# A change to a kernel

A Trainium2 kernel in raw Bass. Each change is traced through the code before it is run; then its result is given, and at the end why.

## The inputs

From the reference program:

~~~python
kernel_name = 'mk_xattn_seq_d4_seqx_r4_e2b37e'
~~~

The reference program's inputs, by name, type and shape:

~~~text
x: float32 [2, 1024, 256]
ctx_1024: float32 [2, 77, 256]
itok_BxS_0_255: int32 [2, 1024]
mask_Bx1x1xS2_if1: int32 [2, 1, 1, 77]
L0_xattn_w_qkv: float32 [256, 768]
L0_xattn_b_qkv: float32 [768]
L0_xattn_w_ckv: float32 [256, 512]
L0_xattn_b_ckv: float32 [512]
L0_xattn_g1: float32 [256]
L0_xattn_be1: float32 [256]
L0_xattn_g2: float32 [256]
L0_xattn_be2: float32 [256]
L0_xattn_gf: float32 [256]
L0_xattn_bf: float32 [256]
L0_xattn_w1: float32 [256, 1024]
L0_xattn_b1: float32 [1024]
L0_xattn_w2: float32 [1024, 256]
L0_xattn_b2: float32 [256]
L1_xattn_Wq: float32 [3, 256, 256]
L1_xattn_bq: float32 [3, 256]
L1_xattn_Wk: float32 [3, 256, 256]
L1_xattn_bk: float32 [3, 256]
L1_xattn_Wv: float32 [3, 256, 256]
L1_xattn_bv: float32 [3, 256]
L1_xattn_gamma: float32 [3, 256]
L1_xattn_beta: float32 [3, 256]
L1_xattn_Wff: float32 [3, 256, 256]
L1_xattn_bff: float32 [3, 256]
L2_xattn_gamma_q: float32 [256]
L2_xattn_gamma_kv: float32 [256]
L2_xattn_Wq: float32 [256, 256]
L2_xattn_Wk: float32 [256, 256]
L2_xattn_Wv: float32 [256, 256]
L2_xattn_Wo: float32 [256, 256]
L3_xattn_wv: float32 [16, 16]
L3_xattn_wk: float32 [16, 16]
L3_xattn_wq: float32 [16, 16]
L3_xattn_w_out: float32 [256, 256]
L3_xattn_b_out: float32 [256]
L3_xattn_g1: float32 [256]
L3_xattn_beta1: float32 [256]
L3_xattn_w_ff1: float32 [256, 1024]
L3_xattn_b_ff1: float32 [1024]
L3_xattn_w_ff2: float32 [1024, 256]
L3_xattn_b_ff2: float32 [256]
L3_xattn_g2: float32 [256]
L3_xattn_beta2: float32 [256]
~~~

## The kernel

This version passes the check below. Parts that the changes do not touch are left out, as marked.

~~~python
from contextlib import ExitStack
import concourse.bass as bass
from concourse import mybir
F32 = mybir.dt.float32
F32R = mybir.dt.float32r
BF16 = mybir.dt.bfloat16
I32 = mybir.dt.int32
ALU = mybir.AluOpType
ACT = mybir.ActivationFunctionType
AX = mybir.AxisListType
ds = bass.ds
B, T, D, F, SC = 2, 1024, 256, 1024, 77
P = 128
TOK = B * T
NT = TOK // P
TB = T // P
CH = 512
# ... lines 18 to 24 left out
NCOLS = 60
MASKED = -1.0e37
NEG1 = -4294967296.0
NEG3_ROUND = -9.972771014849226e+19
LOWEST = -3.0e38
Q_RUNS = [(0, 3), (0, 2), (0, 1)]
# ... lines 31 to 37 stand in the diff
         self.out) = s
class NormSems:
    def __init__(self, s):
        self.step, self.var_ready, self.std_ready, self.scale_ready, self.normed, self.weighted, self.finished = s
class TurnSems:
    def __init__(self, s):
        self.turned, self.taken = s
class SquareSems:
    def __init__(self, s):
        self.product2, self.taken2 = s
class FeedForwardSems:
    def __init__(self, s):
        self.hid_product, self.hid_ready, self.hid_used, self.added = s
class KeyMaskSems:
    def __init__(self, s):
        self.row_ready, self.turned, self.row_cast, self.stored, self.spread = s
class ProjectSems:
    def __init__(self, s):
        self.product, self.evacuated, self.split, self.step, self.v_product, self.v_taken, self.v_ready = s[0:7]
        self.stored, self.v_stored, self.first_part = s[7:11], s[11:15], s[15]
# ... lines 58 to 67 stand in the diff
class ValueItem:
    def __init__(self, mms, p, row, g, dst):
        self.mms, self.p, self.row, self.g, self.dst = mms, p, row, g, dst
class KeyTile:
    def __init__(self, c, kind, j, diag, q0, first, last, index):
        self.c, self.kind, self.j, self.diag, self.q0 = c, kind, j, diag, q0
        self.first, self.last, self.index = first, last, index
class Attention:
# ... lines 76 to 84 stand in the diff
def build(nc, a, out):
    with ExitStack() as ctx:
        program(nc, ctx, a, out)
def program(nc, ctx, a, out):
    def sb(name, shape, dt=F32):
        return ctx.enter_context(nc.sbuf_tensor(name, shape, dt))
    def lasting(prefix, n):
        return [ctx.enter_context(nc.semaphore(f"{prefix}_{i}")) for i in range(n)]
    sets = [[ctx.enter_context(nc.semaphore(f"set{r}_{i}")) for i in range(SEMAPHORES)] for r in range(3)]
    taken = {}
    def sems(stage, kind, count):
        n = taken.get(stage, 0)
        taken[stage] = n + count
        assert taken[stage] <= SEMAPHORES
        return kind(sets[stage % 3][n:n + count])
# ... lines 100 to 102 left out
    Y = sb("y_tok", [P, NT * D])
# ... lines 104 to 132 left out
    MP = sb("neg_max_parts", [32, 3, 3, P], BF16)
    MPR = sb("neg_max_parts_r", [16, 3, 2, P], F32R)
# ... lines 135 to 144 left out
    PS = ctx.enter_context(nc.psum_tensor("banks", [P, 8, CH], F32))
# ... lines 146 to 149 left out
    PB = XT[:, :].rearrange("p (s r h n) -> p s r h n", s=2, r=2, h=2)
# ... lines 151 to 168 left out
    def need(e, sem, value):
        if not (isinstance(value, int) and value <= 0):
            e.wait_ge(sem, value)
# ... lines 172 to 179 left out
    def row(R, names, name):
        return R[:, names.index(name), :]
    ld = LoadSems(lasting("load", 11))
# ... lines 183 to 201 left out
    def load_block3(e):
# ... lines 203 to 205 left out
        e.wait_ge(ld.cleared, 1)
# ... lines 207 to 237 left out
    def ln(stage):
        return sems(stage, NormSems, 7)
# ... lines 240 to 243 left out
    def ln_vector(e, s, src, mode, eps, add=None, weighted=None):
        def statistics(c):
# ... lines 246 to 260 left out
            elif mode == "unbiased":
                e.tensor_scalar(VE[:, v], var, D / (D - 1.0), None, ALU.mult).then_inc(s.var_ready, 1)
            else:
                e.tensor_scalar(VE[:, v], var, eps, None, ALU.add).then_inc(s.var_ready, 1)
        def scales(c):
# ... lines 266 to 275 left out
            e.scalar_tensor_tensor(NB[:, v], MV[:, v, 0], -1.0, RS[:, v], ALU.mult, ALU.mult).then_inc(s.scale_ready, 1)
# ... lines 277 to 289 left out
    def ln_gpsimd(e, s, z, g, dst):
        for c in range(NC):
            e.wait_ge(s.normed, c + 1)
            e.tensor_tensor(four(dst, c), four(z, c), wide(g), ALU.mult).then_inc(s.weighted, 1)
    def ln_scalar(e, s, src, dst, mode, tn=None, cols=None):
# ... lines 295 to 307 left out
    def ctx_rms_vector(e, s, g, eps):
# ... lines 309 to 321 left out
        for b in range(B):
            e.scalar_tensor_tensor(CTXN[0:SC, b, :], CTXN[0:SC, b, :], RS[0:SC, b:b + 1], g[0:SC, :],
                                   ALU.mult, ALU.mult).then_inc(s.normed, 1)
# ... lines 325 to 327 left out
    def turn_chunk(e, s, c, src, ready=None):
# ... lines 329 to 344 left out
    def turn_tensor(e, s, src, ready=None):
# ... lines 346 to 350 left out
    def turn_square_tensor(e, tn, sq, w, src, ready=None):
# ... lines 352 to 359 left out
    def turn_ctx_tensor(e, s, src, ready=None, value=1):
# ... lines 361 to 375 left out
    VT = [SCR[:, :], OT[:, :], VS[:, 1, P:P + CH], VS[:, 1, P + CH:P + 2 * CH]]
    def part(parts, it, i, k):
# ... lines 378 to 388 left out
    def project_tensor(e, s, sections):
        for is_feature, it, i in in_order(sections):
# ... lines 391 to 395 left out
            else:
                need(e, s.v_taken, i - 3)
                for sl, mms in it.mms:
                    for j, (l, r) in enumerate(mms):
                        m = e.matmul(PS[0:it.p, 4 + i % 4, sl], l, r, start=(j == 0), stop=(j == len(mms) - 1))
                m.then_inc(s.v_product, 1)
    def project_scalar(e, s, sections, parts):
        for is_feature, it, i in in_order(sections):
# ... lines 404 to 406 left out
            need(e, s.split, i - 1)
            e.activation(RBUF[:, i % 2, 0:it.n], PS[:, i % 4, 0:it.n], it.func, bias=it.bias).then_inc(s.evacuated, 1)
            if i >= 4:
                e.wait_ge(s.stored[i % 4], 16 * (i // 4))
            e.activation(part(parts, it, i, 0), PS[:, i % 4, 0:it.n], it.func, bias=it.bias).then_inc(s.first_part, 1)
    def project_vector(e, s, sections, parts, relu):
# ... lines 413 to 418 left out
        vw = 32 if parts == 3 else 64
        hv = D // (16 if parts == 3 else 64)
        if parts == 3:
# ... lines 422 to 424 left out
        def value(v, i):
# ... lines 426 to 428 left out
            dst = VT[i % 4][0:v.p, 0:hv * vw].rearrange("p (h w) -> p h w", w=vw)[:, :, 0:D // hv]
            src = PS[0:v.p, 4 + i % 4, 0:D].rearrange("p (h w) -> p h w", h=hv)
            if v.row is None:
                e.tensor_copy(dst, src).then_inc(s.v_taken, 1)
            else:
                r = v.row[0:v.p, :].rearrange("p (h w) -> p h w", h=hv)
                e.tensor_tensor(dst, src, r, ALU.add).then_inc(s.v_taken, 1)
            if relu:
                e.wait_ge(s.v_taken, i + 1)
                e.tensor_scalar(dst, dst, 0.0, None, ALU.max).then_inc(s.v_ready, 1)
        for is_feature, it, i in in_order(sections):
# ... lines 440 to 444 left out
            p1 = part(parts, it, i, 0)
            if parts == 3:
                p2, p3 = (part(parts, it, i, k) for k in (1, 2))
                step(e.tensor_tensor(r, r, p1, ALU.subtract))
                step(e.tensor_copy(p2, r))
                e.tensor_tensor(p3, r, p2, ALU.subtract).then_inc(s.split, 1)
            else:
                e.tensor_tensor(part(parts, it, i, 1), r, p1.bitcast(F32), ALU.subtract).then_inc(s.split, 1)
    def project_sync(e, s, sections, parts, relu, A):
        def stored_after(feat, val):
            for u in range(4):
                need(e, s.stored[u], 16 * ((feat + 3 - u) // 4))
            for u in range(4):
                need(e, s.v_stored[u], 16 * ((val + 3 - u) // 4))
# ... lines 459 to 464 left out
        def load(k, upto):
            if pieces[k] == 0:
                stored_after(*loads[k][2:])
                if k == 0:
                    e.wait_ge(A.s.cleared, 1)
            while pieces[k] < upto:
                loads[k][1](e, A, pieces[k])
                pieces[k] += 1
        for number, (is_feature, it, i) in enumerate(in_order(sections)):
            if is_feature:
                e.wait_ge(s.split, i + 1)
                src = P3[:, i % 4] if parts == 3 else P2[i % 4].bitcast(F32)
                e.dma_start(it.dst, src[:, :, 0:it.n]).then_inc(s.stored[i % 4], 16)
                nf += 1
            else:
                e.wait_ge(s.v_ready if relu else s.v_taken, i + 1)
                e.dma_start(it.dst, VT[i % 4][0:it.p, 0:it.g * 128].rearrange("p (g w) -> p g w", g=it.g))\
                    .then_inc(s.v_stored[i % 4], 16)
                nv += 1
            for k, x in enumerate(loads):
                if number + 1 >= x[0] and pieces[k] < LOAD_PIECES:
                    load(k, pieces[k] + 1)
        for k in range(len(loads)):
            if pieces[k] < LOAD_PIECES:
                load(k, LOAD_PIECES)
        stored_after(nf, nv)
    def project(stage):
        return sems(stage, ProjectSems, 16)
    def q_items(b, w, off, dst, bias, func, diag=False):
        its = []
        for half in range(T // CH):
            c = b * (T // CH) + half
            for m in range(KT):
# ... lines 498 to 501 left out
                its.append(FeatureItem(
                    mms=mms, n=CH, func=func, bias=0.0 if bias is None else COL[:, bias + m:bias + m + 1],
                    reverse=dst is k3_dst, dst=dst(b, m)[:, :, half * CH:(half + 1) * CH]))
        return its
    def c_items(w, off, dst, bias, func, diag=False):
        its = []
        for m in range(KT):
# ... lines 509 to 512 left out
            its.append(FeatureItem(
                mms=mms, n=B * SC, func=func, bias=0.0 if bias is None else COL[:, bias + m:bias + m + 1],
                reverse=dst is c3_dst, dst=dst(m)))
# ... lines 516 to 522 left out
    def v_items(b, w, off, rowv, dst, ngroup, tile0):
        its = []
        for t in range(b * TB, (b + 1) * TB):
            mms = [(XTF[:, k, t * P:(t + 1) * P], w[:, k, off:off + D]) for k in range(KT)]
            its.append(ValueItem(mms=[(slice(0, D), mms)], p=P, row=rowv, g=ngroup,
                                       dst=dst[b, :, :, t % TB + tile0, :].rearrange("g p w -> p g w")))
        return its
    def vc_items(w, off, rowv, dst, ngroup, diag=False):
        its = []
        for b in range(B):
            lhs = [CTXT[:, k, b * SC:(b + 1) * SC] for k in range(KT)]
            if diag:
                mms = [(slice(k * P, (k + 1) * P), [(lhs[k], w)]) for k in range(KT)]
            else:
                mms = [(slice(0, D), [(lhs[k], w[:, k, off:off + D]) for k in range(KT)])]
# ... lines 538 to 550 stand in the diff
        A.loop = self_keys and not masked
        A.ahead = 1 if self_keys else 2
        A.pairs = A.nh // 2
        A.tiles = []
# ... lines 555 to 560 stand in the diff
                                               first=i == 0, last=i == len(keys) - 1, index=len(A.tiles)))
        A.nt = len(A.tiles)
        A.nt0 = sum(t.c == 0 for t in A.tiles)
        A.steps = A.nt * A.pairs
        A.chunks = []
        if ctx_keys and not window:
            n, size = A.nh * TB, 5 if self_keys else 6
            A.chunks += [("ctx", i, min(size, n - i), 0) for i in range(0, n, size)]
        if self_keys:
            A.chunks += [("self", h, i, half) for h in range(A.nh) for i in range(TB) for half in range(2)
                         if not causal or i * P >= half * CH]
# ... lines 572 to 580 stand in the diff
            A.loads = 4
        A.first_loads = (4 if dh == 16 else 7) * (not self_keys)
        A.constants_kept = constants_kept
        return A
    def order(A, r):
        def products(dg):
            return [("A", dg, i) for i in range(len(A.chunks))]
        m = [("M", 1, 0)] * (not A.window)
# ... lines 589 to 592 left out
        o = [[] for _ in range(A.nt + 1)]
        late = int(A.sums)
# ... lines 595 to 600 left out
        start = 3 if A.self and A.dh == 64 else 0
        span = A.nt + 1 if A.ahead == 2 else A.nt - 4 if A.dh == 16 else A.nt - 2
# ... lines 603 to 605 left out
        o[min(A.nt0 + 1, A.nt)].insert(0, ("C", 0, 0))
        o[min(A.nt0 + 2, A.nt)] += [(w, 0, 0) for w in A.outs]
# ... lines 608 to 610 left out
    def numbered(A, i, r):
        def count(k):
            return sum(x[0] != "C" for items in A.work[k + 1] for x in items)
        first = sum(count(k) for k in range(-1, r))
        turn = sum(count(k + 1) for k in range(A.turn)) if A.loop else 0
        assert turn % 2 == 0
        n, res = 0, []
        for items in A.work[r + 1]:
            row = []
            for w, dg, k in items:
                row.append((w, dg, k, i * turn + (first + n), 6 + (first + n) % 2))
# ... lines 622 to 624 left out
    def each_step(A, e, run):
        run(0, -1)
        run(0, 0)
        if A.loop:
            with e.Fori(0, (A.n - 2) // A.turn) as i:
                for r in range(A.turn):
                    run(i, r + 1)
        else:
            for r in range(1, A.n - 1):
                run(0, r)
        run(0, A.n - 1)
        run(0, A.n)
    def loaded_value(A, i, k):
        return (i + (k // A.slots + 1)) * (16 * A.loads) + 16 * A.first_loads * (slot_of(A, k) == 0)
    def slot_of(A, k):
        return k % A.slots
# ... lines 641 to 643 left out
    def slot16(A, u):
        if A.self:
            at = u * (2048 + 2 * (P + T))
            q, k = STK1[:, at:at + 2048], STK1[:, at + 2048:at + 2048 + 2 * (P + T)]
        else:
            q, k = STK1[:, (u + 1) * 2048:(u + 2) * 2048], STK1[:, 0:2048]
        return q.bitcast(BF16).rearrange("p (h n) -> p h n", h=4), \
            k.bitcast(BF16).rearrange("p (h n) -> p h n", h=4 if A.self else 32)
    def slot64(A, u):
        if A.self:
            return [STK1[:, u * 8192 + 2048 * i:u * 8192 + 2048 * (i + 1)].rearrange("p (h n) -> p h n", h=2)
                    for i in range(4)]
        q = [STK1[:, u * 4096 + 2048 * i:u * 4096 + 2048 * (i + 1)] for i in range(2)]
        return [x.rearrange("p (h n) -> p h n", h=2) for x in q] + \
            [STK1[:, 12288 + 1024 * i:12288 + 1024 * (i + 1)].rearrange("p (h n) -> p h n", h=8) for i in range(2)]
    def head_of_k(A, g, h):
        if A.self:
            return h
        return g * A.nh + h if A.dh == 64 else (4 * (g % 2) + h) * 2 * B + g // 2 % 2 * B + g // 4
    def slot_v(A, g, u):
        return V_SLOTS[u] if A.self else VS1[:, g * P:(g + 1) * P]
    def load_group(e, A, g, u, pieces=(0, 1, 2, 3)):
        sem = A.s.loaded[u]
        if A.dh == 16:
            q, k = slot16(A, u)
            row = 0
            for piece, ((q0, q1), (k0, k1)) in enumerate(zip(Q_RUNS, K_RUNS)):
                sl = slice(row, row + 16 * (q1 - q0))
                row = sl.stop
                if piece not in pieces:
                    continue
                def rows(parts, a, b):
                    return parts[g // 2, a:b, :, 4 * (g % 2):4 * (g % 2) + 4, :].rearrange("k d h n -> (k d) h n")
                context = C3[k0:k1, :, 4 * (g % 2):4 * (g % 2) + 4, g // 2 % 2, g // 4].rearrange("k d h n -> (k d) h n")
                e.dma_start(q[sl, :, :], rows(Q3, q0, q1)).then_inc(sem, 16)
                if A.self:
                    e.dma_start(k[sl, :, P:P + T], rows(K3, k0, k1)).then_inc(sem, 16)
                    e.dma_start(k[sl, :, 0:SC], context).then_inc(sem, 16)
            if A.self and 3 in pieces:
                v = V16.rearrange("b g p t w -> (b g p) (t w)")
                e.dma_start(V_SLOTS[u][:, 128:1152], v[g * P:(g + 1) * P, 128:1152]).then_inc(sem, 16)
                e.dma_start(V_SLOTS[u][0:SC, 0:128], v[g * P:g * P + SC, 0:128]).then_inc(sem, 16)
        else:
            qa, qb, ka, kb = (x.bitcast(F32) for x in slot64(A, u))
            def rows(parts, part):
                return parts[part, g * P:(g + 1) * P, :].rearrange("(h d) n -> d h n", h=2)
            loads = [(0, qa[0:64], rows(Q2, 0)), (1, qa[64:P], rows(Q2, 1)), (2, qb[0:64], rows(Q2, 0))]
            if A.self:
                loads += [(0, ka[0:64], rows(K2, 0)), (1, ka[64:P], rows(K2, 0)), (2, kb[0:64], rows(K2, 1)),
                          (3, VS[:, u, 0:1024], V64.rearrange("b g p t w -> (b g) p (t w)")[g])]
            for piece, dst, src in loads:
                if piece in pieces:
                    e.dma_start(dst, src).then_inc(A.s.loaded[u + 2] if A.self and piece >= 2 else sem, 16)
    def load_context(e, A, piece):
        sem = A.s.loaded[0]
        if piece == 3:
            V = V16 if A.dh == 16 else V64
            e.dma_start(VS1[0:SC, 0:A.n * P].rearrange("p (g w) -> p g w", g=A.n),
                        V.rearrange("b g p t w -> p (b g) t w")[0:SC, :, 0, :]).then_inc(sem, 16)
        elif A.dh == 16:
            k = slot16(A, 0)[1]
# ... lines 705 to 708 left out
        else:
            ka, kb = (x.bitcast(F32) for x in slot64(A, 0)[2:])
            dst, part = [(ka[0:64], 0), (ka[64:P], 0), (kb[0:64], 1)][piece]
            for b in range(B):
                e.dma_start(dst[:, 4 * b:4 * b + 4, 0:SC],
                            C2[part, :, b].rearrange("(h d) n -> d h n", d=64)).then_inc(sem, 16)
    LOAD_PIECES = 4
    def load_first(e, A, piece):
# ... lines 717 to 727 stand in the diff
    def clear_slots(e, A):
        s = A.s
        if A.ctx:
            for u in range(A.slots if A.self else 1):
                fill(e, V_SLOTS[u][:, 0:P] if A.self else VS1[:, 0:A.n * P], 0.0)
        for u in range(0 if A.constants_kept else A.slots):
            if A.dh == 16:
                if A.self or u == 0:
                    k = slot16(A, u)[1]
                    fill(e, k[:, :, 0:P], 0.0)
                    fill(e, k[K16:K16 + M_ROWS, :, 0:SC], 1.0)
                if A.self:
                    fill(e, k[K16:K16 + M_ROWS, :, P:P + T], 1.0)
            else:
                qa, qb, ka, kb = (x.bitcast(F32) for x in slot64(A, u))
                fill(e, qb[64:96, :, :], 0.0)
                if A.self or u == 0:
                    if A.ctx:
                        fill(e, ka[:, :, :], 0.0)
                        fill(e, kb[0:64, :, :], 0.0)
                    fill(e, kb[64:96, :, :], 0.0)
                    fill(e, kb[64:66, :, 0:T if A.self else SC], 1.0)
# ... lines 750 to 758 stand in the diff
                if t.first:
                    if r > 0:
                        e.wait_ge(s.denominated, 2 * r + t.c - 1)
                    e.tensor_scalar(total, p, 1.0, None, ALU.mult)
                else:
                    e.tensor_tensor(total, total, p, ALU.add)
# ... lines 765 to 794 stand in the diff
            need(e, s.chunk_free, n - 1)
            if w == "A":
                v = slot_of(A, r + dg)
                if k == 0:
                    e.wait_ge(s.loaded[v], loaded_value(A, i, r + dg))
                kind, h, qt, half = A.chunks[k]
                q, keys = slot16(A, v) if A.dh == 16 else slot64(A, v)[0::2]
                rows = K16 if A.dh == 16 else P
                if kind == "ctx":
                    wide = SC if A.dh == 16 else SC + 1
                    for j in range(qt):
                        hj, tj = divmod(h + j, TB)
                        add_mask = A.masked and A.dh == 16
                        o = PS[:, bank, j * 80:j * 80 + wide]
                        m = e.matmul(o, q[0:rows, hj, tj * P:(tj + 1) * P],
                                     keys[0:rows, head_of_k(A, r + dg, hj), 0:wide], start=True, stop=not add_mask, skip_group_check=True)
# ... lines 811 to 814 left out
                else:
                    wide = min(CH, (qt + 1) * P - half * CH) if A.causal else CH
                    diag = A.causal and qt // 4 == half
                    k0 = half * CH + (P if A.dh == 16 else 0)
                    m = e.matmul(PS[:, bank, 0:wide], q[0:rows, h, qt * P:(qt + 1) * P], keys[0:rows, h, k0:k0 + wide],
                                 start=True, stop=not diag, skip_group_check=True)
                    if diag:
                        m = e.matmul(PS[:, bank, wide - P:wide], IDB[:, :], CM_S[:, :], start=False, stop=True,
                                     skip_group_check=True)
            elif w == "M":
                e.wait_ge(s.max_ready, i * A.turn + (r + dg + 1))
                m = e.transpose(PS[0:A.nh * TB, bank, 0:P], MX[:, 0:A.nh * TB], ID[:, :])
            else:
                e.wait_ge(s.copied, (i * A.turn + (r + dg)) * 2 + (k + 1))
                rows = OT[:, :] if w == "E" else OD[:, :]
                p = P if w == "E" else 64
                for j in range(4):
                    m = e.transpose(PS[:, bank, j * p:(j + 1) * p], rows[:, j * P:(j + 1) * P], ID[0:p, 0:p])
            m.then_inc(s.chunk_ready, 1)
        def scores(t, pair, i, r):
            st = t.index * A.pairs + pair
            need(e, s.gated if A.window else s.p_ready, (i * A.turn + r) * A.steps + (st - 1))
            for hh in range(2):
                h, bank = 2 * pair + hh, 2 * (st % 2) + hh
                o = PS[:, bank, 0:CH - t.q0]
                qs = slice(t.c * CH + t.q0, (t.c + 1) * CH)
                if A.dh == 16:
                    q, k = slot16(A, slot_of(A, r))
                    rows = K16 + M_ROWS * (not A.window)
# ... lines 844 to 846 left out
                    if t.diag:
                        m = e.matmul(PS[:, bank, 0:P], IDB[:, :], CM_T[:, :], start=False, stop=True, skip_group_check=True)
                else:
                    qa, qb, ka, kb = slot64(A, slot_of(A, r))
# ... lines 851 to 855 left out
        def with_v(t, part, i, r):
            if part == 0:
                e.wait_ge(s.p_ready, (i * A.turn + r) * A.steps + (t.index + 1) * A.pairs)
                if t.first:
                    need(e, s.copied, (i * A.turn + r - 1) * 2 + (t.c + 1) if A.dh == 16 else (i * A.turn + r) * 2 + t.c)
            bank = 4 + t.c if A.dh == 16 else 4
            w = P // A.nh
            vt = t.j + (1 if t.kind == "self" and A.dh == 16 else 0)
            V = slot_v(A, r, slot_of(A, r))[:, vt * P:(vt + 1) * P].rearrange("p (h w) -> p h w", h=A.nh)
            for h in range(part * A.pairs, (part + 1) * A.pairs):
                m = e.matmul(PS[w * h:w * (h + 1), bank, t.q0:CH], V[:, h, :],
                             PB[:, t.index % 2, h // 2, h % 2, 0:CH - t.q0], start=t.first, stop=t.last,
                             skip_group_check=True)
                if A.dh == 64 and A.ctx:
                    m = e.matmul(PS[32 * h:32 * (h + 1), 5, :], ONESC[:, :], PB[:, t.index % 2, 0, h, :],
                                 start=t.first, stop=t.last, skip_group_check=True)
            if part == 1:
                m.then_inc(s.pv_tile, 1)
        def denominators(g, c):
            e.wait_ge(s.summed, 2 * g + c + 1)
            need(e, s.copied, 2 * g + c)
            for h in range(2):
                m = e.matmul(PS[32 * h:32 * (h + 1), 5, :], ONES[:, :], PSUMS[:, c, h, :], start=True, stop=True,
                             skip_group_check=True)
            m.then_inc(s.denominated, 1)
        def run(i, r):
            work = numbered(A, i, r)
            if A.window and 0 <= r < A.n:
                e.wait_ge(s.loaded[slot_of(A, r)], loaded_value(A, i, r))
            if r == A.n and A.sums:
                denominators(r - 1, 1)
            if r in (-1, A.n):
                for x in work[0]:
                    if x[0] != "C":
                        chunk(*x, i, r)
                return
# ... lines 892 to 898 stand in the diff
                pieces = []
                if idx < A.nt:
                    pieces += [(scores, A.tiles[idx], k) for k in range(A.pairs)]
                if idx > 0:
                    pieces += [(with_v, A.tiles[idx - 1], k) for k in range(2)]
                chunks = [x for x in work[idx] if x[0] != "C"]
                done = 0
                for k, (piece, t, part) in enumerate(pieces):
                    piece(t, part, i, r)
                    upto = (k + 1) * len(chunks) // len(pieces)
                    for x in chunks[done:upto]:
                        chunk(*x, i, r)
                    done = upto
        each_step(A, e, run)
    def attention_scalar(e, A):
        s = A.s
        def run(i, r):
            if r in (-1, A.n):
                return
            g = i * A.turn + r
            for t in A.tiles:
                for pair in range(A.pairs):
                    st = t.index * A.pairs + pair
                    e.wait_ge(s.gated if A.window else s.s_ready, g * A.steps + (st + 1))
                    need(e, s.pv_tile, g * A.nt + (t.index - 1))
                    if A.sums:
                        need(e, s.tile_summed, g * A.nt + (t.index - 1))
                    dst = PB[:, t.index % 2, pair, :, 0:CH - t.q0]
                    if A.window:
                        e.activation(dst, dst, ACT.Square, scale=A.scale).then_inc(s.p_ready, 1)
                    else:
                        bias = 0.0
                        if A.masked:
                            b = g // (A.n // B)
                            col = b if t.kind == "ctx" else b * TB + t.j
                            bias = KB[:, col:col + 1]
                        e.activation(dst, PS[:, 2 * (st % 2):2 * (st % 2) + 2, 0:CH - t.q0], ACT.Exp, scale=A.scale,
                                     bias=bias).then_inc(s.p_ready, 1)
        each_step(A, e, run)
    def attention_vector(e, A):
# ... lines 939 to 943 left out
        def gate(t, r, g):
            st = t.index * A.pairs + r
            e.wait_ge(s.s_ready, g * A.steps + (st + 1))
            need(e, s.pv_tile, g * A.nt + (t.index - 1))
            win = MB[:, ds(g // (A.n // B) * T + t.c * CH, CH)].unsqueeze(1).broadcast_to([P, 2, CH])
            e.scalar_tensor_tensor(PB[:, t.index % 2, r, :, :], PS[:, 2 * (st % 2):2 * (st % 2) + 2, :], 0.0, win,
                                   ALU.max, ALU.mult).then_inc(s.gated, 1)
        def part_of_max(i, n, bank, g):
            kind, h, qt, half = A.chunks[i]
            if A.masked and A.dh == 64:
                need(e, s.chunk_free, n - 1)
            scratch = (SCR[:, :], WA[:, 5248:5248 + CH])[i % 2]
            if kind == "ctx":
                src = PS[:, bank, 0:qt * 80].rearrange("p (j n) -> p j n", j=qt)[:, :, 0:SC]
                if A.masked and A.dh == 64:
                    m = MB[:, ds(g // (A.n // B) * SC, SC)].unsqueeze(1).broadcast_to([P, qt, SC])
                    tmp = scratch[:, 0:qt * SC].rearrange("p (j n) -> p j n", j=qt)
                    e.tensor_tensor(tmp, src, m, ALU.add)
                    e.drain()
                    src = tmp
                e.tensor_reduce(maxf[:, h:h + qt, 2], src, AX.X, ALU.max).then_inc(s.chunk_free, 1)
            elif A.masked:
                k0 = g // (A.n // B) * T + half * CH
                e.tensor_tensor_reduce(scratch, PS[:, bank, :], MB[:, k0:k0 + CH], 1.0, LOWEST, ALU.add, ALU.max,
                                       maxp[:, h, qt, half:half + 1]).then_inc(s.chunk_free, 1)
            else:
                wide = min(CH, (qt + 1) * P - half * CH)
                e.tensor_reduce(maxp[:, h, qt, half:half + 1], PS[:, bank, 0:wide], AX.X, ALU.max).then_inc(s.chunk_free, 1)
            if i == len(A.chunks) - 1:
                e.drain()
                e.tensor_reduce(MX[:, 0:A.nh * TB].rearrange("p (h t) -> p h t", h=A.nh), maxp, AX.X, ALU.max)\
                    .then_inc(s.max_ready, 1)
# ... lines 976 to 997 stand in the diff
                e.tensor_scalar(rc, den, 1e-6, None, ALU.max)
                e.drain()
                den = rc
            r = e.reciprocal(rc, den)
            if A.query_mask:
                t0 = g // (A.n // B) * TB + 4 * c
                e.drain()
                r = e.tensor_tensor(rc, rc, QM[:, t0:t0 + 4].unsqueeze(2).broadcast_to([P, 4, A.nh]), ALU.mult)
            return r
        def output(w, n, bank, g, c):
            if w == "D":
                den = PS[:, bank, 0:256].rearrange("p (j h w) -> p j h w", j=4, h=2)[:, :, :, 0]
                reciprocal(den, g, c).then_inc(s.chunk_free, 1)
                return
            o = PS[:, bank, :].rearrange("p (j h w) -> p j h w", j=4, h=A.nh)
            if A.dh == 16:
# ... lines 1014 to 1017 left out
            dst = Y[:, :].rearrange("p (b c j g w) -> p b c j g w", b=B, c=2, j=4, g=per)[
                :, ds(b, 1), c, :, ds(g % per, 1), :].rearrange("p o j q (h w) -> p (o j q) h w", h=A.nh)
            rc = RC[:, 0:4 * A.nh].rearrange("p (j h) -> p j h", j=4).unsqueeze(3).broadcast_to([P, 4, A.nh, A.dh])
            e.tensor_tensor(dst, o[:, :, :, 0:A.dh], rc, ALU.mult).then_inc(s.chunk_free, 1)
        def run(i, r):
            g = i * A.turn + r
            for idx, items in enumerate(numbered(A, i, r)):
                if A.window and r not in (-1, A.n) and idx < A.nt:
                    for pair in range(A.pairs):
                        gate(A.tiles[idx], pair, g)
                for w, dg, k, n, bank in items:
                    if w == "C":
                        last = A.nt0 if k == 0 else A.nt
                        e.wait_ge(s.pv_tile, (g + dg) * A.nt + last)
                        if A.sums:
                            e.wait_ge(s.denominated, 2 * (g + dg) + k + 1)
                        if A.dh == 64:
                            e.tensor_copy(OD[:, :], PS[0:64, 5, :])
                        e.tensor_copy(OT[:, :], PS[:, 4 + k if A.dh == 16 else 4, :]).then_inc(s.copied, 1)
                        continue
                    e.wait_ge(s.chunk_ready, n + 1)
                    if w == "A":
                        part_of_max(k, n, bank, g + dg)
                    elif w == "M":
                        split_max((r + dg) % 3, bank)
                    else:
                        output(w, n, bank, g + dg, k)
        each_step(A, e, run)
    HID = Y[:, :].rearrange("p (m n) -> p m n", m=F // P)
    MT_F = F // P
    def ffn_tensor(e, s, w1, w2):
        def hidden(i):
            c, m = divmod(i, MT_F)
            need(e, s.hid_ready, i - 3)
            for k in range(KT):
                mm = e.matmul(PS[:, i % 4, :], w1[:, k, m * P:(m + 1) * P], XTF[:, k, c * CH:(c + 1) * CH],
                              start=k == 0, stop=k == KT - 1)
            mm.then_inc(s.hid_product, 1)
        def second(i):
            c, m = divmod(i, MT_F)
            e.wait_ge(s.hid_ready, i + 1)
            if m == 0:
                need(e, s.added, 2 * (c - 1))
            for t in range(4):
                mm = e.matmul(PS[:, 4 + 2 * (c % 2) + t // 2, t % 2 * D:(t % 2 + 1) * D], HID[:, m, t * P:(t + 1) * P],
# ... lines 1063 to 1070 left out
    def ffn_scalar(e, s, func, col):
        for i in range(NC * MT_F):
            e.wait_ge(s.hid_product, i + 1)
            need(e, s.hid_used, i - 7)
            m = i % MT_F
            e.activation(HID[:, m, :], PS[:, i % 4, :], func, bias=COL[:, col + m:col + m + 1]).then_inc(s.hid_ready, 1)
# ... lines 1077 to 1079 left out
    def ffn_vector(e, s, b2):
        add_row(e, b2)
        for c in range(NC):
            e.wait_ge(s.hid_used, (c + 1) * MT_F)
            for k in range(2):
                x = X[:, 4 * c + 2 * k:4 * c + 2 * k + 2, :]
                e.tensor_tensor(x, x, PS[:, 4 + 2 * (c % 2) + k, :].rearrange("p (t d) -> p t d", t=2), ALU.add)\
                    .then_inc(s.added, 1)
    def square_tensor(e, s, w, pairs_of_tiles):
        for j in pairs_of_tiles:
            need(e, s.taken2, j - 3)
            for t in range(2):
                for k in range(KT):
                    tt = 2 * j + t
                    m = e.matmul(PS[:, j % 4, t * D:(t + 1) * D], XTF[:, k, tt * P:(tt + 1) * P], w[:, k, :],
                                 start=k == 0, stop=k == KT - 1, skip_group_check=True)
            m.then_inc(s.product2, 1)
    def square_vector(e, s, bias=None, leaky=None):
        if bias is not None:
            add_row(e, bias)
        for j in range(NT // 2):
            e.wait_ge(s.product2, j + 1)
            o = PS[:, j % 4, :].rearrange("p (t d) -> p t d", t=2)
# ... lines 1103 to 1105 left out
            else:
# ... lines 1107 to 1110 left out
                e.scalar_tensor_tensor(z, y, 0.2, y, ALU.mult, ALU.max)
                e.drain()
                e.tensor_tensor(x, x, z, ALU.add)
    def key_masks_vector(e, layer):
# ... lines 1115 to 1117 left out
        if layer == 0:
# ... lines 1119 to 1122 left out
            e.tensor_scalar(KB[0:SC, 0:B], KZ[0:SC, 0:B], NEG1, None, ALU.mult)
        else:
            e.tensor_scalar(KZ[:, :], KSUM[:, :], 0.0, None, ALU.is_equal)
            e.drain()
            e.tensor_scalar(KB[:, :], KZ[:, :], NEG1, None, ALU.mult)
    turn = lambda n: sems(n, TurnSems, 2)
    sq = lambda n: sems(n, SquareSems, 2)
    ff = lambda n: sems(n, FeedForwardSems, 4)
    mk = lambda n: sems(n, KeyMaskSems, 5)
    L = [6 + 4 * l for l in range(3)]
    at0 = attention(3, 16, 8, ctx_keys=True, self_keys=True, causal=True, scale=0.25)
# ... lines 1134 to 1136 left out
    at2 = attention(20, 16, 8, ctx_keys=True, window=True, scale=0.25)
    at3 = attention(24, 16, 8, ctx_keys=True, scale=0.0625, masked=True)
    p0, p1, p2, p3 = project(2), [project(l + 1) for l in L], project(19), project(23)
# ... lines 1140 to 1143 left out
    tn0, tn0c, tn0f = turn(1), turn(1), turn(4)
    tn1, tn1f, m1 = [turn(l) for l in L], [turn(l + 3) for l in L], [mk(l) for l in L]
    tn2, tn2c, tn2o = turn(18), turn(18), turn(21)
    tn3, tn3c, tn3o, tn3f = turn(22), turn(22), turn(25), turn(26)
# ... lines 1148 to 1169 left out
    r3 = lambda n: RA[:, ROWS_L3.index(n), :]
# ... lines 1171 to 1174 left out
    def _(e):
# ... lines 1176 to 1179 left out
        project_sync(e, p0, sections0, 3, False, at0)
        nxt()
        attention_sync(e, at0)
# ... lines 1183 to 1186 left out
        for l in range(3):
# ... lines 1188 to 1204 left out
            project_sync(e, p1[l], sections1[l], 2, True, at1[l])
# ... lines 1206 to 1214 left out
        project_sync(e, p2, sections2, 3, False, at2)
        nxt()
        attention_sync(e, at2)
# ... lines 1218 to 1222 left out
        project_sync(e, p3, sections3, 3, False, at3)
        nxt()
        attention_sync(e, at3)
# ... lines 1226 to 1233 left out
        e.wait_ge(ld.out, 16 * NC)
    @block.gpsimd
    def _(e):
        nxt = lambda: next_stage(e, "gpsimd")
        load_pool(e)
        nxt()
# ... lines 1240 to 1246 stand in the diff
        nxt()
        e.memset(WA[:, 4608:4992], 0.0).then_inc(ld.cleared, 1)
        for l in range(3):
            nxt()
            clear_slots(e, at1[l])
            nxt()
            attention_gpsimd(e, at1[l])
            nxt()
            ln_gpsimd(e, ln1[l], Y3, row(RB, ROWS_L1, f"gamma{l}"), X)
            nxt()
# ... lines 1257 to 1268 stand in the diff
        nxt()
        nxt()
        ln_gpsimd(e, ln3o, Y3, r3("g2"), X)
    @block.tensor
    def _(e):
# ... lines 1274 to 1280 left out
        attention_tensor(e, at0)
# ... lines 1282 to 1286 left out
        for l in range(3):
# ... lines 1288 to 1290 left out
            e.transpose(PS[0:n, 0, 0:p], KZ[0:p, 0:n], ID[0:p, 0:p]).then_inc(m1[l].turned, 1)
            nxt()
            project_tensor(e, p1[l], sections1[l])
# ... lines 1294 to 1301 left out
        project_tensor(e, p2, sections2)
        nxt()
        attention_tensor(e, at2)
# ... lines 1305 to 1310 left out
        project_tensor(e, p3, sections3)
        nxt()
        attention_tensor(e, at3)
# ... lines 1314 to 1321 left out
    def _(e):
# ... lines 1323 to 1329 left out
        attention_scalar(e, at0)
# ... lines 1331 to 1336 left out
        for l in range(3):
# ... lines 1338 to 1340 left out
            e.activation(KZB[0:n, 0:p], PS[0:n, 0, 0:p], ACT.Copy, scale=NEG1 * 8).then_inc(m1[l].row_cast, 1)
            nxt()
            project_scalar(e, p1[l], sections1[l], 2)
# ... lines 1344 to 1352 left out
        project_scalar(e, p2, sections2, 3)
        nxt()
        attention_scalar(e, at2)
# ... lines 1356 to 1361 left out
        project_scalar(e, p3, sections3, 3)
        nxt()
        attention_scalar(e, at3)
# ... lines 1365 to 1373 left out
    def _(e):
# ... lines 1375 to 1380 left out
        attention_vector(e, at0)
# ... lines 1382 to 1388 left out
        for l in range(3):
# ... lines 1390 to 1392 left out
            project_vector(e, p1[l], sections1[l], 2, True)
# ... lines 1394 to 1471 left out
~~~

## The check

Each version is built for the chip and then run in the instruction-level simulator with its race detector on. The run must end, and the outputs must be finite and agree with the reference within bounds. A version can fail by a data race, a semaphore race, a deadlock, NaN or inf, wrong values, a read of memory that it has not written, or a refusal by the build. The simulator fills memory that was never written with NaN and refuses most reads of bytes that still belong to an earlier tile.

## Change 1, to the kernel above

~~~diff
--- before.py
+++ after.py
@@ -31,7 +31,7 @@
 K_RUNS = [(0, 3), (1, 3), (2, 3)]
 K16 = 96
 M_ROWS = 3
-SEMAPHORES = 21
+SEMAPHORES = 23
 class LoadSems:
     def __init__(self, s):
         (self.x, self.w0, self.w1a, self.w1b, self.w1c, self.w2, self.w3, self.ctx, self.masks, self.cleared,
@@ -58,10 +58,9 @@
 class AttentionSems:
     def __init__(self, s):
         (self.s_ready, self.p_ready, self.gated, self.pv_tile, self.copied, self.chunk_ready, self.chunk_free,
-         self.max_ready, self.max_split, self.cleared, self.sending) = s[0:11]
-        self.loaded = s[11:18]
-        if len(s) > 18:
-            self.summed, self.denominated, self.tile_summed = s[18:21]
+         self.max_ready, self.max_split, self.cleared, self.summed, self.denominated, self.tile_summed) = s[0:13]
+        self.loaded = s[13:20]
+        self.rows_sent = s[20:23]
 class FeatureItem:
     def __init__(self, mms, n, func, bias, reverse, dst):
         self.mms, self.n, self.func, self.bias, self.reverse, self.dst = mms, n, func, bias, reverse, dst
@@ -76,9 +75,6 @@
     def __init__(self, dh, n, ctx, self_keys, causal, window, scale, masked, query_mask):
         self.dh, self.n, self.ctx, self.self, self.causal = dh, n, ctx, self_keys, causal
         self.window, self.scale, self.masked, self.query_mask = window, scale, masked, query_mask
-class MaxRows:
-    def __init__(self, sems):
-        self.total, self.sems = [0] * len(sems), sems
 class Weights:
     def __init__(self, qkv=None, ckv=None, w1=None, w2=None, out=None, bd=None):
         self.qkv, self.ckv, self.w1, self.w2, self.out, self.bd = qkv, ckv, w1, w2, out, bd
@@ -538,13 +534,12 @@
             its.append(ValueItem(mms=mms, p=SC, row=rowv, g=ngroup,
                                        dst=dst[b, :, 0:SC, 0, :].rearrange("g p w -> p g w")))
         return its
-    m_rows = MaxRows(lasting("max_rows_slot", 3))
     def attention(stage, dh, groups, ctx_keys=False, self_keys=False, causal=False, window=False, scale=1.0,
                   masked=False, query_mask=False, constants_kept=False):
         A = Attention(dh=dh, n=groups, ctx=ctx_keys, self_keys=self_keys, causal=causal, window=window, scale=scale,
                             masked=masked, query_mask=query_mask)
         A.sums = dh == 64 and self_keys
-        A.s = sems(stage, AttentionSems, 21)
+        A.s = sems(stage, AttentionSems, 23)
         A.nh = 4 if dh == 16 else 2
         A.slots = (3 if self_keys else 7) if dh == 16 else (2 if self_keys else 3)
         A.turn = 3
@@ -555,6 +550,7 @@
         for c in range(2):
             n_self = 0 if not self_keys else 4 * (c + 1) if causal else TB
             keys = [("ctx", 0)] * ctx_keys + [("self", j) for j in range(n_self)]
+            keys.sort(key=lambda x: (x[0] == "self") + (x[0] == "self" and not (causal and x[1] >= 4 * c)))
             for i, (kind, j) in enumerate(keys):
                 diag = causal and kind == "self" and j >= 4 * c
                 A.tiles.append(KeyTile(c=c, kind=kind, j=j, diag=diag, q0=P * (j - 4 * c) if diag else 0,
@@ -572,9 +568,6 @@
         A.outs = ("E",) if dh == 16 else ("D", "E")
         A.parts = 3 if dh == 16 else 2
         A.work = [order(A, r) for r in range(-1, A.n + 1)]
-        A.rows_before = list(m_rows.total)
-        for g in range(0 if window else groups):
-            m_rows.total[g % 3] += 16 * A.parts
         q_loads, kv_loads = (3, 4 * (ctx_keys + self_keys)) if dh == 16 else (3, 4)
         A.loads = q_loads + kv_loads * self_keys
         if dh == 64 and self_keys:
@@ -717,11 +710,34 @@
         load_group(e, A, 0, 0, (piece,))
     def attention_sync(e, A):
         s = A.s
-        for g in range(1, A.n):
-            if A.self and g == 2:
-                e.wait_ge(m_rows.sems[0], 16 * A.parts + A.rows_before[0])
-            need(e, s.pv_tile, (g - A.slots + 1) * A.nt)
-            load_group(e, A, g, slot_of(A, g))
+        def load(g):
+            if g < A.n:
+                need(e, s.pv_tile, (g - A.slots + 1) * A.nt)
+                load_group(e, A, g, slot_of(A, g))
+        def send_rows(g):
+            u = slot_of(A, g)
+            e.wait_ge(s.loaded[u], loaded_value(A, 0, g))
+            if A.self and A.dh == 64:
+                e.wait_ge(s.loaded[u + 2], (g // A.slots + 1) * 48)
+            e.wait_ge(s.max_split, g + 1)
+            for part in range(A.parts):
+                if A.dh == 16:
+                    dst, src = slot16(A, u)[0][K16 + part:K16 + part + 1], MP[0:32, g % 3, part, :]
+                else:
+                    dst, src = slot64(A, u)[1][64 + part:65 + part].bitcast(F32), MPR[0:16, g % 3, part, :].bitcast(F32)
+                e.dma_start(dst.rearrange("o h (t n) -> o (h t) n", n=P), src).then_inc(s.rows_sent[g % 3], 16)
+        first = 1 if A.self else 2
+        lead = A.slots - 1 if A.self else 3
+        for g in range(1, first + 1):
+            load(g)
+        if not A.window:
+            send_rows(0)
+        for g in range(first + 1, lead + (not A.self)):
+            load(g)
+        for g in range(A.n - 1):
+            if not A.window:
+                send_rows(g + 1)
+            load(g + lead + 1)
     def fill(e, where, value):
         e.memset(where, value)
         e.drain()
@@ -750,9 +766,7 @@
         e.drain().then_inc(s.cleared, 1)
     def attention_gpsimd(e, A):
         s = A.s
-        if A.window:
-            return
-        def sum_tiles(r):
+        for r in range(A.n if A.sums else 0):
             for t in A.tiles:
                 e.wait_ge(s.p_ready, r * A.steps + t.index + 1)
                 p, total = PB[:, t.index % 2, 0, :, :], PSUMS[:, t.c, :, :]
@@ -765,30 +779,6 @@
                 e.drain().then_inc(s.tile_summed, 1)
                 if t.last:
                     e.sem_inc(s.summed, 1)
-                if t.index == A.nt - 3:
-                    send(0, r)
-        def run(i, r):
-            if A.sums and 0 <= r < A.n:
-                sum_tiles(r)
-            elif r < A.n:
-                send(i, r)
-        def send(i, r):
-            k = r + 1
-            if k >= A.n:
-                return
-            u = slot_of(A, k)
-            e.wait_ge(s.loaded[u], loaded_value(A, i, k))
-            if A.self and A.dh == 64:
-                e.wait_ge(s.loaded[u + 2], (k // A.slots + 1) * 48)
-            e.wait_ge(s.max_split, i * A.turn + (k + 1))
-            e.sem_inc(s.sending, 1)
-            for part in range(A.parts):
-                if A.dh == 16:
-                    dst, src = slot16(A, u)[0][K16 + part:K16 + part + 1], MP[0:32, k % 3, part, :]
-                else:
-                    dst, src = slot64(A, u)[1][64 + part:65 + part].bitcast(F32), MPR[0:16, k % 3, part, :].bitcast(F32)
-                e.dma_start(dst.rearrange("o h (t n) -> o (h t) n", n=P), src).then_inc(m_rows.sems[k % 3], 16)
-        each_step(A, e, run)
     def attention_tensor(e, A):
         s = A.s
         def chunk(w, dg, k, n, bank, i, r):
@@ -892,7 +882,7 @@
             if A.self and A.dh == 64:
                 e.wait_ge(s.loaded[slot_of(A, r) + 2], (r // A.slots + 1) * 48)
             if not A.window:
-                e.wait_ge(m_rows.sems[r % 3], (i + (r // 3 + 1)) * (16 * A.parts) + A.rows_before[r % 3])
+                e.wait_ge(s.rows_sent[r % 3], (i + (r // 3 + 1)) * (16 * A.parts))
             for idx in range(A.nt + 1):
                 if A.sums and (idx == A.nt0 + 1 or (idx == 1 and r > 0)):
                     denominators(r - (idx == 1), int(idx == 1))
@@ -976,22 +966,19 @@
         def split_max(v, bank):
             w = A.nh * TB
             mt = MT[0:w, :]
+            p1 = MP[0:w, v, 0, :] if A.dh == 16 else MPR[0:w, v, 0, :]
+            e.tensor_scalar(p1, PS[0:w, bank, 0:P], -1.0, None, ALU.mult)
             e.tensor_scalar(mt, PS[0:w, bank, 0:P], -1.0, None, ALU.mult).then_inc(s.chunk_free, 1)
             e.drain()
             if A.dh == 16:
-                p1, p2, p3 = (MP[0:w, v, k, :] for k in range(3))
-                e.tensor_copy(p1, mt)
-                e.drain()
+                p2, p3 = (MP[0:w, v, k, :] for k in (1, 2))
                 e.tensor_tensor(mt, mt, p1, ALU.subtract)
                 e.drain()
                 e.tensor_copy(p2, mt)
                 e.drain()
                 e.tensor_tensor(p3, mt, p2, ALU.subtract).then_inc(s.max_split, 1)
             else:
-                hi, lo = MPR[0:w, v, 0, :], MPR[0:w, v, 1, :]
-                e.tensor_copy(hi, mt)
-                e.drain()
-                e.tensor_tensor(lo, mt, hi.bitcast(F32), ALU.subtract).then_inc(s.max_split, 1)
+                e.tensor_tensor(MPR[0:w, v, 1, :], mt, p1.bitcast(F32), ALU.subtract).then_inc(s.max_split, 1)
         def reciprocal(den, g, c):
             rc = RC[:, 0:4 * A.nh].rearrange("p (j h) -> p j h", j=4)
             if A.window:
@@ -1240,7 +1227,6 @@
         nxt()
         clear_slots(e, at0)
         nxt()
-        attention_gpsimd(e, at0)
         nxt()
         ln_gpsimd(e, ln02, Y3, row(RA, ROWS_L0, "g2"), Y3)
         nxt()
@@ -1257,12 +1243,10 @@
         nxt()
         clear_slots(e, at2)
         nxt()
-        attention_gpsimd(e, at2)
         for _ in range(3):
             nxt()
         clear_slots(e, at3)
         nxt()
-        attention_gpsimd(e, at3)
         nxt()
         nxt()
         ln_gpsimd(e, ln3, Y3, r3("g1"), X)
~~~

### Trace

1. Hunks in order.
   - `SEMAPHORES` goes from 21 to 23, in three sets.
   - `AttentionSems` loses `sending`, and `rows_sent = s[20:23]` is added. `loaded` moves to `s[13:20]`.
   - `MaxRows`, `m_rows` and `rows_before` go.
   - `keys.sort(...)` reorders tiles, which affects the PV accumulation in bank 5.
   - `attention_sync` is rewritten. SP now issues both group loads and max-row sends, through `first` and `lead`. It touches the `STK1` slots, `MP`/`MPR`, `loaded`, `pv_tile`, `max_split` and `rows_sent`.
   - `attention_gpsimd` keeps only the tile sums.
   - `attention_tensor` waits on `rows_sent`.
   - `split_max` writes part one straight from PSUM, then `mt`.
   - The GpSimd block drops its calls for at0, at2 and at3.

2. Semaphore counts. The name tuple has 13 entries for `s[0:13]`, then 7 entries (13 to 19), then 3 (20 to 22), so 23 in all. The `assert taken[stage] <= SEMAPHORES` holds for 23 at stages 3, 20 and 24. The total is 69 for the sets plus 11 for load. Before it was 63 + 11 + 3 = 77, and now it is 80, against the 256 that the Trainium skill overview gives. This closes.

3. Key order. Can the sort break an accumulation group? For at0 (ctx, self, causal) with c=0, the context tile has key 0 and the diagonal tiles j=0..3 have key 1. For c=1 the order is ctx, j=4..7 (key 1), then j=0..3 (key 2). The first tile is ctx with `q0=0`, so `start=t.first` covers columns 0:512 before any shorter diagonal tile adds to its own columns. `PB[..., 0:CH - t.q0]` is written by scalar and read by `with_v` with the same `t`. The number of tiles is unchanged: 5 for c=0 and 9 for c=1, so `nt=14` and `nt0=5`. Non-causal lists keep their order because the sort is stable. This closes.

4. `split_max`. The first instruction reads `PS[0:w, bank, 0:P]` and writes bf16 `MP`, or `MPR` in F32R. The second reads the same bank, writes `mt` and increments `chunk_free`. Could TensorE overwrite the bank while the first read is in flight? The Trainium skill's PSUM page calls the VectorE queue strict FIFO, and the increment sits on the later instruction of that queue. The VectorE page adds that a next op that is not held starts early, but its DRAIN description has the pipe empty between ops. The later read stands behind the first in that queue, so its completion comes after the first's. `e.drain()` precedes the subtraction that reads both `mt` and `p1`. The values match: p1 is the rounding of the negated maximum, as it was through the copy. `MPR` viewed as F32 in the subtraction is unchanged. Only one PSUM tensor is an input. This closes.

5. The `rows_sent` counts on the tensor side. In at0, n=8 and parts=3, so each send adds 48 to `rows_sent[g % 3]`. The wait is `(i + (r // 3 + 1)) * 48`. For run(0,0) that is 48 on index 0. In the loop with i=0, r=3 (g=3) it is 96 on index 0, which is the second send there. The last run has r=7 and gives 144 on index 1, for groups 1, 4 and 7. The arithmetic agrees, provided that SP reaches all the sends.

6. SP order for at0, by hand. The values are `dh == 16` and `self_keys=True`, so `A.slots = 3`.
   - `first = 1 if A.self else 2` gives 1.
   - `lead = A.slots - 1` gives 2.
   - `for g in range(1, first + 1)` is range(1, 2), so load(1) goes into slot 1. The `need` value is (1-3+1)*14 = -14, so there is no wait.
   - `send_rows(0)` waits for `loaded[0]` and `max_split` 1, then issues three DMAs.
   - `for g in range(first + 1, lead + (not A.self))` is range(2, 2 + 0), which is empty.
   - Main loop, g=0: `send_rows(1)`, then `load(g + lead + 1)` = load(3), into slot 0.
   - Main loop, g=1: `send_rows(2)`, then load(4).
   - Main loop, g=2: `send_rows(3)`, then load(5).
   
   The loaded groups are 1, 3, 4, 5, 6 and 7. Group 2 is in none of the loops.

7. Is group 2 loaded anywhere else? The old code did it here: `for g in range(1, A.n)` included g=2 and `load_group(e, A, g, slot_of(A, g))`. `load_first` ends with `load_group(e, A, 0, 0, (piece,))`, which is group 0. The `project_sync` preload for at0 is not altered, and the old `attention_sync` issued all of groups 1 to 7 on top of it with counts that passed. `loaded_value` counts one load of `16 * A.loads` per group. With a preload of group 2 as well, slot 2 would have been loaded twice for one count. Nothing printed adds another group 2 load.

8. What do the waiters on slot 2 ask? In `send_rows(2)`, u = 2 and the wait is `e.wait_ge(s.loaded[2], loaded_value(A, 0, 2))`. `A.loads` = 3 + 4*2 = 11, so the value is (0 + 0 + 1)*176 + 0 = 176. The only increments of `loaded[2]` come from loads with slot 2, groups 2 and 5. Load(5) comes after `send_rows(2)` in SP's own program, and SP stops there. `loaded[2]` stays at 0.
   TensorE stops too. In the run for r=1, the chunk ("A", 1, 0) waits for `loaded[slot_of(A, 2)]` >= 176. Then `max_ready` for group 2 never comes, `max_split` never reaches 3, and later `s_ready` and `pv_tile` stop. Can SP reach that wait at all? `send_rows(1)` needs `loaded[1]` = 176, which load(1) delivers, and `max_split` 2, from the chunks in run 0. Load(3) needs `pv_tile` >= (3-3+1)*14 = 14. The last PV tile of group 0 falls in run(0,0) at idx = nt, before the block. If SP does reach it, it hangs at `send_rows(2)`; TensorE hangs in either case.

9. Other attentions.
   - A self `dh == 64` stage has slots 2 and lead 1. range(2, 1) is empty, then load(2) follows `send_rows(1)`, so no group is missed.
   - at2 and at3 are non-self, so first=2, lead=3 and range(3, 4) loads 3, followed by 4, 5, 6 and 7. No group is missed.
   
   The fault belongs to at0 alone, the first attention of the program.

10. Does a race come before it in at0? Sends write partitions 96 to 98 of the q slot. The loads write q rows 0 to 95: `Q_RUNS` lengths 3+2+1 = 6, times 16, is 96. The send waits for the slot's full load count. Load(3) into slot 0 waits for `pv_tile` 14, and the group's q reads by TensorE come before that in PE program order. An `MP` buffer `v` is rewritten three groups later, after TensorE has waited on its `rows_sent`. No earlier race follows from the printed lines.

11. Weighing. The missing load of group 2 in at0 is certain on every schedule. It leaves `loaded[2]` at 0 against a wait for 176, on both SP and TensorE. The sort, the semaphore layout and `split_max` close. The forecast is a hang in the first attention.

Verdict before the run: it deadlocks (chance of passing: 3 in 100).

### Result

The version deadlocked.

~~~text
DeadlockException: Deadlock detected!
simulate(): machine quiescent with 16 timeline(s) still parked — deadlock:
  Core 0: PE waits for ACT, ACT waits for PE.
  The program has branches, so an instruction said to be still to come may never run.
  Core 0: PE is stuck at I-2909 (Matmult, kernel.py:799): set0_15 (Sem115) is 0 and must be >= 176. ACT I-11104 (Activation, kernel.py:407) would add 1, but comes 738 instructions after I-9798, where ACT is stuck; 43 more instructions would add to it.
  Core 0: ACT is stuck at I-9798 (EventSemaphore, just before kernel.py:925): set0_0 (Sem100) is 29 and must be >= 30. PE I-2900 (Matmult, kernel.py:835) adds 1 on each pass of its loop, and PE is stuck in that loop at I-2909; 271 more instructions would add to it.
  Core 0: PL is stuck at I-1068 (ISA, kernel.py:164): stage_done (Sem169) is 16 and must be >= 20
~~~

## Trying a fix

Steps 6 to 8 found this fault. PE's line shows `set0_15`, which is `loaded[2]` in at0, at 0 against 176; ACT waits behind PE. A repair must load group 2 before `send_rows(2)`, so the preload range must end at `lead + 1` for every kind.

~~~diff
--- before.py
+++ after.py
@@ -733,5 +733,5 @@
         if not A.window:
             send_rows(0)
-        for g in range(first + 1, lead + (not A.self)):
+        for g in range(first + 1, lead + 1):
             load(g)
         for g in range(A.n - 1):
~~~

For at0 the range becomes range(2, 3), so group 2 loads once, after `send_rows(0)`, with no positive `pv_tile` wait, and adds 11 * 16 = 176. The self `dh == 64` range stays empty and the others still load group 3. Each later load waits only for groups whose rows were already sent. The main risk is a fault in later stages that this hang hid, such as a race around the moved sends; the printed counts show none. Chance of passing: 88 in 100.

The patched version passed the check.

The run confirms that the bound cures the fault and that nothing it hid fails the check; the patched version was not run on a chip. It adds no wait and gives up nothing of the change. "must end at `lead + 1` for every kind" is too strong: only at0's range changes its groups. The self `dh == 64` range is empty with either bound, and the non-self range already ended at 4.

## Why change 1 failed

The rule comes from the code: a semaphore wait needs its increments, so in SP's own program each group's load must be issued ahead of the first wait that counts it. Before the change one range issued every group after the first, and the sends stood on GpSimd's queue. A chip would hang too (not run): load(5), the only other source for that count, stands behind SP's wait in `send_rows(2)`.

The trace in hindsight. The forecast was right. Steps 6 and 8 decided it, and the run of the patched version bears them out.

Step 2 is false: "The total is 69 for the sets plus 11 for load" omits `stage_done`, which the message prints as Sem169, so the named semaphores come to at least 81. That is still far under 256.

Step 7 reasoned about the `project_sync` preload, whose list is left out; the 0 in the message settles that no preload filled slot 2. The message also shows `s_ready` at 29: group 0 gave 14 * 2 = 28, so PE got one score step into group 1. The message names no wait of SP, but SP's stop in step 8 follows. That score step stands behind PE's wait on `rows_sent[1]`, so SP had issued `send_rows(1)`; group 0's 14 PV tiles let load(3) pass, and SP's next wait is for `loaded[2]`.

To carry over. When a load loop is split into prologue, lead and steady part with bounds computed from the variant, list the group numbers issued for each variant (self or not, each slot count) and check that none is missing or repeated and that each load comes before the first wait in the same program that counts it.
